# A change to a kernel

A Trainium2 kernel in Tile for eight cores. Each change is traced through the code before it is run; then its result is given, and at the end why.

## The inputs

From the reference program:

~~~python
kernel_name = 'mk_adaln_d1_jaxref_r4_c38039'
~~~

The reference program's inputs, by name, type and shape, before any split over the cores:

~~~text
L0_attn_x: bfloat16 [8, 1024, 256]
L0_attn_W_in: bfloat16 [768, 256]
L0_attn_W_out: bfloat16 [256, 256]
L0_ffn_routing_W: bfloat16 [8, 256]
L0_ffn_expert_bias: bfloat16 [8]
L0_ffn_sW1: bfloat16 [256, 128]
L0_ffn_sb1: bfloat16 [128]
L0_ffn_sW2: bfloat16 [128, 256]
L0_ffn_sb2: bfloat16 [256]
L0_ffn_rW1: bfloat16 [8, 256, 128]
L0_ffn_rb1: bfloat16 [8, 128]
L0_ffn_rW2: bfloat16 [8, 128, 256]
L0_ffn_rb2: bfloat16 [8, 256]
L0_c: bfloat16 [8, 256]
L0_wmod: bfloat16 [256, 1536]
~~~

## The kernel

This version passes the check below.

~~~python
import einops
import numpy as np
import concourse.tile as tile
from concourse import mybir
from concourse.kernels.custom_comms.operand import get_peer_info
from concourse.libnrt import PhysicalAddress
from concourse.replica_groups import logical_to_physical_core_id
F32 = mybir.dt.float32
BF = mybir.dt.bfloat16
F16 = mybir.dt.float16
A = mybir.AluOpType
AF = mybir.ActivationFunctionType
AX = mybir.AxisListType
ET = mybir.EngineType
CORES = ("core_a", "core_b", "hbm")
P = 128
def input_shard_spec():
    return {"L0_attn_x": (CORES, None, None), "L0_c": (CORES, None)}
def _root(arm):
    rank = arm.logical % 8
    root = logical_to_physical_core_id(arm.logical - rank, arm.node_id_4)
    return rank, get_peer_info(arm.pa, PhysicalAddress.from_phys(root % 128, node_id=arm.node_id_4))
def _kappa():
    j = np.arange(6, dtype=np.float32)
    alpha = (j + 1.0) ** (-1.5)
    tail = np.flip(np.cumsum(np.flip(alpha)))
    beta = np.concatenate([np.zeros(1, np.float32), tail[1:]])
    beta = (beta / beta.sum()).astype(np.float64)
    return [float(v) for v in (4 * beta[2], 4 * beta[4], beta[1], 16 * beta[3], beta[5])]
TABLES = {"s": "silu_and_others", "e": "natural_log_exp_and_others"}
class View:
    def __init__(self, lt, idx, chain):
        self.lt, self.idx, self.chain = lt, idx, chain
    def _n(self, f, c):
        return View(self.lt, f(self.idx), self.chain + [c])
    def __getitem__(self, k):
        return self._n(lambda a: a[k], lambda ap: ap[k])
    def rearrange(self, p, **kw):
        return self._n(lambda a: einops.rearrange(a, p, **kw), lambda ap: ap.rearrange(p, **kw))
    def unsqueeze(self, d):
        return self._n(lambda a: np.expand_dims(a, d), lambda ap: ap.unsqueeze(d))
    def to_broadcast(self, s):
        return self._n(lambda a: np.broadcast_to(a, s), lambda ap: ap.to_broadcast(s))
    @property
    def free(self):
        return int(np.prod(self.idx.shape[1:]))
    def span(self):
        i = self.idx
        return int(i.min()), int(i.max())
    def ap(self):
        r = self.lt.base
        for c in self.chain:
            r = c(r)
        return r
class LT:
    def __init__(self, tag, shape, dtype, name):
        self.tag, self.shape, self.dtype, self.name = tag, shape, dtype, name
        self.uses, self.log, self.base, self.slot = [], [], None, None
        n = int(np.prod(shape[1:]))
        self.n = n
        self.bank = 512 if dtype == F32 else 1024
        self.full = np.broadcast_to(np.arange(n, dtype=np.int32).reshape([1] + list(shape[1:])), shape)
    def __getitem__(self, k):
        return View(self, self.full, [])[k]
class Op:
    __slots__ = ("eng", "fn", "cost", "prio", "deps", "lts", "idx", "lat", "start", "end", "ndep", "succ", "tab", "name", "stage", "cols")
class Sched:
    LAT = 0.17
    def __init__(self):
        self.ops, self.tags, self.lts, self.base_prio, self.step = [], {}, [], 0.0, 0.0
        self.lt_psum = set()
    def tag(self, name, pool, bufs, n, dtype, psum=False):
        self.tags[name] = dict(pool=pool, bufs=bufs, n=n, dtype=dtype, psum=psum, tiles=[])
    def tile(self, tag, shape, dtype, name=None, pool=None):
        if tag not in self.tags:
            self.tag(tag, pool, 1, int(np.prod(shape[1:])), dtype)
        lt = LT(tag, list(shape), dtype, name or tag)
        self.lts.append(lt)
        return lt
    stage = None
    def at(self, prio, step=0.01, stage=None):
        self.stage = stage or prio
        self.base_prio, self.step = prio, step
    def add(self, eng, fn, cost, reads, writes, lat=None, name=None):
        o = Op()
        o.eng, o.fn, o.cost, o.lat = eng, fn, cost, self.LAT if lat is None else lat
        o.tab = None
        o.name, o.stage = name, self.stage
        o.prio = self.base_prio
        self.base_prio += self.step
        o.idx = len(self.ops)
        deps, lts = {}, []
        for v, w in [(v, False) for v in reads] + [(v, True) for v in writes]:
            lo, hi = v.span()
            for j, l2, h2, w2 in v.lt.log:
                if (w or w2) and lo <= h2 and l2 <= hi and j != o.idx:
                    deps[j] = deps.get(j, False) or w2
                elif w and w2 and eng == "PE" and self.ops[j].eng == "PE" and lo // v.lt.bank == l2 // v.lt.bank:
                    deps[j] = True
            if v.lt not in lts:
                lts.append(v.lt)
        for v, w in [(v, False) for v in reads] + [(v, True) for v in writes]:
            lo, hi = v.span()
            v.lt.log.append((o.idx, lo, hi, w))
        for t in lts:
            t.uses.append(o.idx)
        o.deps, o.lts = deps, lts
        self.ops.append(o)
        return o
    TICK = 3.413
    FILL = 1e9
    SWITCH = 0.5
    def count(self, t, cols):
        k = int(t / self.TICK)
        self.ticks[k] = self.ticks.get(k, 0) + cols
        self.cols.append((t, cols))
    def window(self, t):
        return sum(c for u, c in self.cols[-60:] if u > t - self.TICK)
    def pe_time(self, t, cols):
        warm = self.ticks.get(int(t / self.TICK) - 1, 0) >= 3060
        return cols / (1950.0 if warm else 1200.0)
    def schedule(self):
        self.ticks, self.cols, self.table = {}, [], None
        for o in self.ops:
            o.end = None
        ops = self.ops
        for o in ops:
            o.succ, o.ndep = [], len(o.deps)
        for o in ops:
            for j in o.deps:
                ops[j].succ.append(o.idx)
        remaining = {id(t): len(t.uses) for t in self.lts}
        slots = {n: [0.0] * t["bufs"] for n, t in self.tags.items()}
        efree, ready, order = {}, {}, []
        avail = {}
        for o in ops:
            if o.ndep == 0:
                avail[o.idx] = 0.0
        hold = {n: [None] * t["bufs"] for n, t in self.tags.items()}
        left = len(ops)
        queue = {n: [] for n in self.tags}
        for t in self.lts:
            if t.uses:
                queue[t.tag].append(t)
        for q in queue.values():
            q.sort(key=lambda t: ops[t.uses[0]].prio)
        def head(n):
            q = queue[n]
            while q[0].slot is not None:
                q.pop(0)
            return q[0]
        while left:
            best = None
            per = {}
            for i, rt in avail.items():
                o = ops[i]
                s = max(rt, efree.get(o.eng, 0.0))
                ok = True
                for t in o.lts:
                    if t.slot is None:
                        fr = [slots[t.tag][k] for k in range(len(slots[t.tag])) if hold[t.tag][k] is None]
                        if not fr or (len(fr) == 1 and head(t.tag) is not t):
                            ok = False
                            break
                        s = max(s, min(fr))
                if ok:
                    if o.tab and o.tab != self.table:
                        s = max(s, efree.get(o.eng, 0.0) + 1.3) + self.SWITCH
                    per.setdefault(o.eng, []).append((s, o.prio, i))
            if not per:
                raise RuntimeError("stuck: " + str([(ops[i].idx, [t.name for t in ops[i].lts]) for i in avail]))
            for e, l in per.items():
                m = min(x[0] for x in l)
                c = min((x for x in l if x[0] <= m + self.EPS), key=lambda x: (x[1], x[0]))
                if best is None or c[0] < best[0]:
                    best = c
            s, _, i = best
            o = ops[i]
            del avail[i]
            for t in o.lts:
                if t.slot is None:
                    k = min((k for k in range(len(slots[t.tag])) if hold[t.tag][k] is None), key=lambda k: slots[t.tag][k])
                    t.slot = k
                    hold[t.tag][k] = t
            if o.tab and o.tab != self.table:
                s -= self.SWITCH
            if o.eng == "PE":
                f = efree.get("PE", 0.0)
                if self.fill_from.end is not None and f < self.fill_from.end + 0.3:
                    f = max(f, self.fill_from.end + 0.3)
                while self.fill_from.end is not None and f + 0.2 < s and self.window(f) < self.FILL:
                    c = self.pe_time(f, 128)
                    self.count(f + c, 96)
                    order.append(None)
                    f += c
                    s = max(s, f)
                o.start = s
                o.end = s + max(self.pe_time(s, o.cost * 1e3), 0.04)
                self.count(o.end, o.cols)
            elif o.tab and o.tab != self.table:
                self.table = o.tab
                order.append(o.tab)
                o.start, o.end = s, s + o.cost
            else:
                o.start, o.end = s, s + o.cost
            efree[o.eng] = o.end
            order.append(o)
            left -= 1
            for t in o.lts:
                remaining[id(t)] -= 1
                if remaining[id(t)] == 0:
                    hold[t.tag][t.slot] = None
                    slots[t.tag][t.slot] = max(ops[u].end + ops[u].lat for u in t.uses)
            for j in o.succ:
                q = ops[j]
                q.ndep -= 1
                if q.ndep == 0:
                    r = 0.0
                    for d, raw in q.deps.items():
                        p = ops[d]
                        if p.eng == q.eng:
                            r = max(r, p.end + (0.0 if p.eng == "PE" else 0.13 if p.lat <= self.LAT else p.lat))
                        else:
                            r = max(r, p.end + p.lat)
                    avail[j] = r
        self.order = order
        self.span = max(o.end for o in order if isinstance(o, Op))
        self.nfill = sum(o is None for o in order)
        return self.span
    def emit(self):
        for n, t in self.tags.items():
            for k in range(t["bufs"]):
                t["tiles"].append(t["pool"].tile([P, t["n"]], t["dtype"], name=f"{n}_{k}"))
        for t in self.lts:
            if t.slot is None:
                continue
            g = self.tags[t.tag]
            b = g["tiles"][t.slot][:]
            if t.dtype != g["dtype"]:
                b = b.bitcast(t.dtype)
            b = b[0 : t.shape[0], 0 : t.n]
            if len(t.shape) > 2:
                names = "abcdef"[: len(t.shape) - 1]
                b = b.rearrange("p (" + " ".join(names) + ") -> p " + " ".join(names), **{c: s for c, s in zip(names, t.shape[1:])})
            t.base = b
        for o in self.order:
            if isinstance(o, str):
                self.load_table(TABLES[o])
            else:
                (o.fn if o else self.filler)()
class Eng:
    def __init__(self, sched, key, obj):
        self._s, self._k, self._o = sched, key, obj
    def __getattr__(self, m):
        def call(*args, **kw):
            views = [a for a in list(args) + list(kw.values()) if isinstance(a, View)]
            out = kw.get("out", args[0] if args else None)
            writes = [out] if isinstance(out, View) else []
            reads = [v for v in views if v is not out]
            cost, lat = _cost(self._k, m, args, kw, out, reads, self._s)
            obj = self._o
            def fn():
                a = [x.ap() if isinstance(x, View) else x for x in args]
                k = {n: (x.ap() if isinstance(x, View) else x) for n, x in kw.items()}
                getattr(obj, m)(*a, **k)
            o = self._s.add(self._k, fn, cost, reads, writes, lat, f"{m}:{out.lt.name if isinstance(out, View) else None}")
            if self._k == "PE":
                mv = args[2] if m == "matmul" else args[1]
                o.cols = (args[2].free if m == "matmul" else out.free) * (4 if mv.lt.dtype == F32 else 1)
            return o
        return call
def _cost(k, m, args, kw, out, reads, sch):
    ps = lambda v: isinstance(v, View) and sch.tags[v.lt.tag]["psum"]
    if m == "dma_start":
        v = out if isinstance(out, View) else reads[0]
        by = v.free * v.idx.shape[0] * (4 if v.lt.dtype == F32 else 2)
        return 0.1 + by / 330e3, 2.0
    n = out.free
    if k == "PE":
        mv = args[2] if m == "matmul" else args[1]
        f4 = mv.lt.dtype == F32
        cols = args[2].free if m == "matmul" else out.free
        c = max(cols, 64) / 1e3
        return (max(0.4, 4 * c) if f4 else c), 0.2
    n = max([n] + [v.free for v in reads if v.idx.shape[0] == out.idx.shape[0]]) if m in ("tensor_reduce", "bn_stats", "max") else n
    anyps = ps(out) or any(ps(v) for v in reads)
    allbf = all(v.lt.dtype in (BF, F16) for v in reads + [out])
    if k == "ACT":
        aps = sum(isinstance(kw.get(q), View) for q in ("scale", "bias"))
        return (0.83 * n + (50 if anyps else 93) + 93 * aps + 60) / 1e3, None
    if k == "DVE":
        if m == "reciprocal":
            r = 6.3
        elif m in ("scalar_tensor_tensor", "tensor_reduce", "bn_stats", "max", "bn_aggr"):
            r = 1.04
        elif anyps:
            r = 1.04
        elif m in ("tensor_tensor", "tensor_sub"):
            r = 0.52 if allbf else 1.04
        else:
            r = 0.26 if allbf else 0.52
        return (r * n + 70) / 1e3, None
    if kw.get("op") == A.pow:
        return 0.35 + 0.16 * n, None
    r = {"tensor_tensor": 2.07 if allbf else 2.24, "tensor_scalar": 3.5, "tensor_copy": 0.95, "memset": 0.95}.get(m, 2.2)
    return (r * n + 70) / 1e3, None
OFF = {'A1': -2.01, 'A2': 2.96, 'A3': 11.77, 'F1': 17.9, 'F2': 26.78, 'PER': 8.93, 'S0': -13.23, 'S1': -11.11, 'S2': 10.56, 'S3': 21.31}
def build(ins, outs, nc, consts, send):
    R = Sched()
    R.EPS = 0.05
    sb, ps = "sb", "ps"
    kap = _kappa()
    clip = float(np.float32(1.0 - 1e-6))
    V, S, G, T = (Eng(R, k, o) for k, o in (("DVE", nc.vector), ("ACT", nc.scalar), ("Pool", nc.gpsimd), ("PE", nc.tensor)))
    D = Eng(R, "SP", nc.sync)
    DA = Eng(R, "ACT", nc.scalar)
    for b in range(3):
        R.tag(f"C{b}", ps, 1, 512, F32, psum=True)
    R.tag("p", ps, 3, 512, F32, psum=True)
    R.tag("y", ps, 2, 512, F32, psum=True)
    def w(name, shape, dtype):
        return R.tile(name, shape, dtype, pool=sb)
    def psum(shape, dtype, name, tag="p"):
        return R.tile(tag, shape, dtype, name)
    def many(tag, bufs, shape, dtype):
        R.tag(tag, sb, bufs, int(np.prod(shape[1:])), dtype)
    x = w("x", [P, 8, 256], BF)
    ccol = w("ccol", [P, 2], BF)
    cst = w("cst", [P, 3, P], BF)
    wmod = w("wmod", [P, 2, 1536], BF)
    win = w("win", [P, 6, 256], BF)
    wout = w("wout", [P, 2, 256], BF)
    rwn = w("rwn", [8, 256], BF)
    ebr = w("ebr", [1, 8], BF)
    b1n = w("b1n", [9, P], BF)
    b2n = w("b2n", [9, 256], BF)
    w1 = w("w1", [P, 2, 9, P], BF)
    w2 = w("w2", [P, 9, 256], BF)
    xsrc = ins["L0_attn_x"][:, :, :].rearrange("a (j p) d -> p (a j) d", p=P)
    wms = ins["L0_wmod"][:, :].rearrange("(k p) e -> p k e", p=P)
    wis = ins["L0_attn_W_in"][:, :].rearrange("(t p) d -> p t d", p=P)
    R.at(OFF["S0"], stage="S0")
    D.dma_start(x[:, 0:2, :], xsrc[:, 0:2, :])
    DA.dma_start(ccol[:], ins["L0_c"][:, :].rearrange("a (k p) -> p (a k)", p=P))
    DA.dma_start(cst[:], consts[:, :].rearrange("p (m s) -> p m s", s=P))
    DA.dma_start(wmod[:, :, 0:512], wms[:, :, 0:512])
    D.dma_start(win[:, 0:4, :], wis[:, 0:4, :])
    D.dma_start(win[:, 4:6, :], wis[:, 4:6, :])
    D.dma_start(x[:, 2:4, :], xsrc[:, 2:4, :])
    D.dma_start(wmod[:, :, 512:1536], wms[:, :, 512:1536])
    D.dma_start(wout[:], ins["L0_attn_W_out"][:, :].rearrange("(t p) d -> p t d", p=P))
    D.dma_start(rwn[:], ins["L0_ffn_routing_W"][:, :])
    D.dma_start(ebr[:], ins["L0_ffn_expert_bias"][:].unsqueeze(0))
    D.dma_start(b1n[0:8, :], ins["L0_ffn_rb1"][:, :])
    D.dma_start(b1n[8:9, :], ins["L0_ffn_sb1"][:].unsqueeze(0))
    D.dma_start(b2n[0:8, :], ins["L0_ffn_rb2"][:, :])
    D.dma_start(b2n[8:9, :], ins["L0_ffn_sb2"][:].unsqueeze(0))
    for k in range(2):
        D.dma_start(w1[:, k, 0:8, :], ins["L0_ffn_rW1"][:, k * P : (k + 1) * P, :].rearrange("e p h -> p e h"))
    D.dma_start(w1[:, :, 8, :], ins["L0_ffn_sW1"][:, :].rearrange("(k p) h -> p k h", p=P))
    D.dma_start(w2[:, 0:8, :], ins["L0_ffn_rW2"][:, :, :].rearrange("e h d -> h e d"))
    D.dma_start(w2[:, 8, :], ins["L0_ffn_sW2"][:, :])
    D.dma_start(x[:, 4:8, :], xsrc[:, 4:8, :])
    idb = cst[:, 2, :]
    half = w("half", [P, 2], F32)
    V.memset(half[:, 0:1], -0.5)
    V.memset(half[:, 1:2], 0.5)
    bm1 = w("bm1", [P, 3], F32)
    for n, v in enumerate((-1.0, -2.5, -0.75)):
        V.memset(bm1[:, n : n + 1], v)
    brow = w("brow", [P, 768], F16)
    onesb = w("onesb", [P, P], F16)
    V.memset(brow[:], 0.0)
    V.memset(onesb[:], 0.0)
    V.memset(onesb[0:3, :], 1.0)
    V.memset(onesb[32:35, :], 1.0)
    SA = w("SA", [P, 10, 5, 32], F32)
    V.memset(SA[:, 0:2, :, :], 0.0)
    ones = w("ones", [P, P], F32)
    V.memset(ones[:], 1.0)
    KAP2 = w("KAP2", [P, 2, 5, 16], F32)
    for b in range(5):
        V.memset(KAP2[:, :, b, :], kap[b])
    onesq = ones
    I32 = w("I32", [P, P], F32)
    U32 = w("U32", [P, P], F32)
    L32 = w("L32", [P, P], F32)
    V.tensor_copy(I32[:], idb)
    def split3(dst, src, tmp):
        V.tensor_copy(dst[0], src)
        V.tensor_sub(tmp, src, dst[0])
        V.tensor_copy(dst[1], tmp)
        V.tensor_sub(tmp, tmp, dst[1])
        V.tensor_copy(dst[2], tmp)
    sc = w("sc", [P, 2], F32)
    sc3 = w("sc3", [P, 3, 2], BF)
    tmp2 = w("tmp2", [P, 2], F32)
    S.activation(sc[:], ccol[:], AF.Silu).tab = "s"
    split3([sc3[:, i, :] for i in range(3)], sc[:], tmp2[:])
    modc = w("modc", [P, 10], F32)
    ca1, cb1, sbc = modc[:, 2:4], modc[:, 8:10], modc[:, 6:8]
    def mods(m0, m1):
        mp = psum([P, 10, 3], F32, "mp")
        for m in range(m0, m1):
            for t in range(2):
                for k in range(2):
                    T.matmul(mp[:, 2 * m + t, :], wmod[:, k, m * 256 + t * P : m * 256 + t * P + P], sc3[:, :, k], start=(k == 0), stop=(k == 1))
        V.tensor_reduce(modc[:, 2 * m0 : 2 * m1], mp[:, 2 * m0 : 2 * m1, :], axis=AX.X, op=A.add)
    mods(0, 2)
    V.tensor_scalar(ca1, ca1, 1.0, None, op0=A.add)
    WT = w("WT", [P, 2, 768], BF)
    for k in range(2):
        wtp = psum([P, 512], BF, "wtp")
        for t in range(4):
            T.transpose(wtp[:, t * P : (t + 1) * P], win[:, t, k * P : (k + 1) * P], idb)
        S.activation(WT[:, k, 0:512], wtp[:], AF.Copy, scale=0.25)
    wvp = psum([P, 2, 2, P], BF, "wvp")
    for k in range(2):
        for t in range(2):
            T.transpose(wvp[:, k, t, :], win[:, 4 + t, k * P : (k + 1) * P], idb)
    S.copy(WT[:, :, 512:768], wvp[:].rearrange("p k t q -> p k (t q)"))
    sa3 = w("sa3", [P, 3, 2], BF)
    split3([sa3[:, i, :] for i in range(3)], modc[:, 0:2], tmp2[:])
    for n0, n1 in ((0, 512), (512, 768)):
        brp = psum([3, 512], F32, "brp")
        for k in range(2):
            T.matmul(brp[:, 0 : n1 - n0], sa3[:, :, k], WT[:, k, n0:n1], start=(k == 0), stop=(k == 1))
        S.copy(brow[0:3, n0:n1], brp[:, 0 : n1 - n0])
        V.tensor_tensor(brow[32:35, n0:n1], brp[:, 0 : n1 - n0], brow[0:3, n0:n1], op=A.subtract)
    zz = w("zz", [P, P], BF)
    V.memset(zz[:], 0.0)
    fill_ready = R.ops[-1]
    CB = [R.tile(f"C{b}", [P, 512], F32) for b in range(3)]
    T.matmul(CB[2][:, 416:512], zz[:], zz[:, 0:96], start=True, stop=True, skip_group_check=True)
    fill_ready = R.ops[-1]
    R.at(OFF["S1"], stage="S1")
    V.tensor_copy(U32[:], cst[:, 0, :])
    V.tensor_copy(L32[:], cst[:, 1, :])
    C16 = w("C16", [P, 5, 2, P], F16)
    for b in range(5):
        V.tensor_scalar(C16[:, b, :, :], cst[:, 0:2, :], kap[b], None, op0=A.mult)
    R.at(OFF["S2"], stage="S2")
    mods(2, 5)
    V.tensor_scalar(cb1, cb1, 1.0, None, op0=A.add)
    def gate(dst, src, n, wd):
        a, s = w(f"ga_{n}", [P, wd], F32), w(f"gs_{n}", [P, wd], F32)
        S.activation(a[:], src, AF.Abs)
        V.tensor_scalar(a[:], a[:], 0.25, None, op0=A.max)
        V.tensor_scalar(s[:], src, 0.0, 2.0, op0=A.is_ge, op1=A.mult)
        V.scalar_tensor_tensor(dst, s[:], -1.0, a[:], op0=A.add, op1=A.mult)
    gac = w("gac", [P, 2], F32)
    gate(gac[:], modc[:, 4:6], "a", 2)
    WoG = w("WoG", [P, 2, 256], BF)
    WoT = w("WoT", [P, 2, 256], BF)
    for t in range(2):
        V.tensor_scalar(WoG[:, t, :], wout[:, t, :], gac[:, t : t + 1], None, op0=A.mult)
    wop = psum([P, 2, 256], BF, "wop")
    for c in range(2):
        for t in range(2):
            T.transpose(wop[:, c, t * P : (t + 1) * P], WoG[:, t, c * P : (c + 1) * P], idb)
    S.copy(WoT[:], wop[:])
    rwT = w("rwT", [P, 2, 8], F32)
    rwc = w("rwc", [P, 2, 8], F32)
    rwp = psum([P, 2, 8], BF, "rwp")
    for k in range(2):
        T.transpose(rwp[:, k, :], rwn[:, k * P : (k + 1) * P], idb[0:8, 0:8])
    V.tensor_copy(rwT[:], rwp[:])
    for k in range(2):
        V.tensor_scalar(rwc[:, k, :], rwT[:, k, :], cb1[:, k : k + 1], None, op0=A.mult)
    mnp = psum([P, 8], F32, "mnp")
    for k in range(2):
        T.matmul(mnp[:], ones[:], rwc[:, k, :], start=(k == 0), stop=(k == 1))
    for k in range(2):
        V.scalar_tensor_tensor(rwc[:, k, :], mnp[:], -1.0 / 256, rwc[:, k, :], op0=A.mult, op1=A.add)
    tmp16 = w("tmp16", [P, 2, 8], F32)
    R1 = w("R1", [P, 2, 2, 8], BF)
    R2 = w("R2", [P, 2, 2, 8], BF)
    def split2(dst, src):
        V.tensor_copy(dst[:, :, 0, :], src)
        V.tensor_tensor(tmp16[:], src, dst[:, :, 0, :], op=A.subtract)
        V.tensor_copy(dst[:, :, 1, :], tmp16[:])
    split2(R1, rwc[:])
    WoF = w("WoF", [P, 2, 256], F32)
    V.tensor_copy(WoF[:], WoG[:])
    r2p = psum([P, 2, 8], F32, "r2p")
    for c in range(2):
        for t in range(2):
            T.matmul(r2p[:, c, :], WoF[:, t, c * P : (c + 1) * P], rwc[:, t, :], start=(t == 0), stop=(t == 1))
    r2s = w("r2s", [P, 2, 8], F32)
    V.tensor_copy(r2s[:], r2p[:])
    split2(R2, r2s[:])
    sbb = w("sbb", [P, 2, P], F32)
    for k in range(2):
        V.tensor_scalar(sbb[:, k, :], ones[:], sbc[:, k : k + 1], None, op0=A.mult)
    eb32 = w("eb32", [1, 8], F32)
    V.tensor_copy(eb32[:], ebr[:])
    c8p = psum([P, 8], F32, "c8p")
    for k in range(2):
        T.matmul(c8p[:], sbb[:, k, :], rwT[:, k, :], start=(k == 0), stop=False)
    T.matmul(c8p[:], ones[0:1, :], eb32[:], start=False, stop=True)
    cst8 = w("cst8", [P, 8], F32)
    V.tensor_copy(cst8[:], c8p[:])
    R.at(OFF["S3"], stage="S3")
    scb = w("scb", [P, 3, 2, P], BF)
    for i in range(3):
        for k in range(2):
            V.tensor_scalar(scb[:, i, k, :], ones[:], sc3[:, i, k : k + 1], None, op0=A.mult)
    gp = psum([P, 256], F32, "gp")
    for i in range(3):
        for k in range(2):
            T.matmul(gp[:], scb[:, i, k, :], wmod[:, k, 1280:1536], start=(i + k == 0), stop=(i + k == 3))
    gbr = w("gbr", [P, 256], F32)
    gbb = w("gbb", [P, 256], F32)
    S.copy(gbr[:], gp[:])
    gate(gbb[:], gbr[:], "b", 256)
    b1p = psum([P, 16], BF, "b1p")
    b1 = w("b1", [P, 9], F32)
    T.transpose(b1p[:, 0:9], b1n[:], idb[0:9, 0:9])
    V.tensor_copy(b1[:], b1p[:, 0:9])
    b2g = w("b2g", [P, 256], BF)
    V.memset(b2g[:], 0.0)
    V.tensor_tensor(b2g[0:9, :], b2n[:], gbb[0:9, :], op=A.mult)
    sel = w("sel", [P, 8, P], BF)
    for e in range(8):
        V.tensor_copy(sel[:, e, :], cst[:, 2, e : e + 1].to_broadcast([P, P]))
    w2g = w("w2g", [P, 9, 256], BF)
    for e in (8, 0, 1, 2, 3, 4, 5, 6, 7):
        G.tensor_tensor(w2g[:, e, :], w2[:, e, :], gbb[:], op=A.mult)
    xT = w("xT", [P, 2, 1024], BF)
    oT = w("oT", [P, 2, 1024], BF)
    Cs = [CB[b // 2][:, (b % 2) * 256 : (b % 2) * 256 + 256] for b in range(5)]
    Cd = CB[2][:, 256:416]
    many("st", 2, [P, 2, 6], F32)
    many("mv", 2, [P, 2, 2], F32)
    many("rr", 2, [P, 2], F32)
    many("hn", 2, [P, 512], F32)
    many("hi", 2, [P, 512], F16)
    many("lo", 2, [P, 512], F16)
    many("B", 2, [P, 5120], F32)
    many("Z", 1, [P, 1024], F32)
    many("um", 1, [P, 1024], F32)
    many("vb", 2, [P, 512], BF)
    many("Pv", 3, [P, 2560], BF)
    many("H", 3, [P, 512], F32)
    many("Sq", 2, [P, 160], F32)
    many("Qp", 2, [P, 2560], BF)
    many("dn", 2, [P, 160], F32)
    many("rd", 2, [P, 32], F32)
    many("o", 2, [P, 512], BF)
    many("r2", 2, [P, 2], F32)
    many("nm2", 2, [P, 2], F32)
    many("h2", 2, [P, 512], BF)
    many("h2T", 2, [P, 512], BF)
    many("sm", 6, [P, 16], F32)
    many("mx", 2, [P, 16], F32)
    cfxs = [w(f"cfx{n}", [P, 2, P], BF) for n in range(2)]
    for q in cfxs:
        V.memset(q[:], 0.0)
        V.memset(q[:, :, 8:9], 1.0)
    many("cfT", 2, [P, 256], BF)
    many("hd", 5, [P, 512], BF)
    many("mine", 2, [P, 512], BF)
    st8 = {}
    def stats(src, st, mv, t):
        V.bn_stats(st[:, t, :], src)
        V.bn_aggr(mv[:, t, :], st[:, t, :])
    def rsqrt(dst_, var, n):
        V.tensor_scalar(dst_, var, 1e-5, None, op0=A.add)
        G.tensor_tensor(dst_, dst_, half[:, 0:1].to_broadcast([P, n]), op=A.pow)
    fl = dict(skip_group_check=True)
    def A1(i):
        d = st8.setdefault(i, {})
        st = R.tile("st", [P, 2, 6], F32)
        mv = R.tile("mv", [P, 2, 2], F32)
        rr = R.tile("rr", [P, 2], F32)
        hn = R.tile("hn", [P, 2, 256], F32)
        hi = R.tile("hi", [P, 2, 256], F16)
        lo = R.tile("lo", [P, 2, 256], F16)
        for t in range(2):
            stats(x[:, 2 * i + t, :], st, mv, t)
        rsqrt(rr[:], mv[:, :, 1], 2)
        for t in range(2):
            V.tensor_scalar(hn[:, t, :], x[:, 2 * i + t, :], mv[:, t, 0:1], rr[:, t : t + 1], op0=A.subtract, op1=A.mult)
        hT = psum([P, 2, 256], F32, "hT")
        for t in range(2):
            for k in range(2):
                T.transpose(hT[:, k, t * P : (t + 1) * P], hn[:, t, k * P : (k + 1) * P], I32[:])
        for k in range(2):
            S.activation(hi[:, k, :], hT[:, k, :], AF.Copy, scale=ca1[:, k : k + 1])
            V.scalar_tensor_tensor(lo[:, k, :], hT[:, k, :], ca1[:, k : k + 1], hi[:, k, :], op0=A.mult, op1=A.subtract)
        d.update(hi=hi, lo=lo)
    def A2(i):
        d = st8[i]
        hi, lo = d["hi"], d["lo"]
        B = R.tile("B", [P, 5, 2, 512], F32)
        Z = R.tile("Z", [P, 2, 512], F32)
        um = R.tile("um", [P, 2, 512], F32)
        vb = R.tile("vb", [P, 2, 256], BF)
        for t in range(2):
            ts = slice(t * P, (t + 1) * P)
            qk = psum([P, 512], F32, "qk")
            T.matmul(qk[:], onesb[:], brow[:, 0:512], start=True, stop=False)
            for k in range(2):
                T.matmul(qk[:], hi[:, k, ts], WT[:, k, 0:512], start=False, stop=False)
                T.matmul(qk[:], lo[:, k, ts], WT[:, k, 0:512], start=False, stop=(k == 1))
            V.tensor_scalar(B[:, 2, t, :], qk[:], clip, -clip, op0=A.min, op1=A.max)
            S.activation(B[:, 0, t, :], B[:, 2, t, :], AF.Square)
        vp = psum([P, 2, 256], F32, "vp")
        for t in range(2):
            ts = slice(t * P, (t + 1) * P)
            T.matmul(vp[:, t, :], onesb[:], brow[:, 512:768], start=True, stop=False)
            for k in range(2):
                T.matmul(vp[:, t, :], hi[:, k, ts], WT[:, k, 512:768], start=False, stop=(k == 1))
        S.copy(vb[:], vp[:])
        S.activation(um[:], B[:, 0, :, :], AF.Identity, bias=bm1[:, 2:3])
        S.activation(Z[:], B[:, 0, :, :], AF.Square, scale=4.0, bias=bm1[:, 1:2])
        S.activation(B[:, 1, :, :], B[:, 0, :, :], AF.Square, scale=2.0, bias=bm1[:, 0:1])
        G.tensor_tensor(B[:, 3, :, :], um[:], B[:, 2, :, :], op=A.mult)
        V.scalar_tensor_tensor(B[:, 4, :, :], Z[:], -1.25, B[:, 2, :, :], op0=A.add, op1=A.mult)
        Pv = R.tile("Pv", [P, 5, 2, 256], BF)
        sl = slice(2 + 2 * i, 4 + 2 * i)
        for b in (2, 0, 1, 3, 4):
            if b < 2:
                V.scalar_tensor_tensor(Pv[:, b, :, :], B[:, b, :, 256:512], -0.5, vb[:], op0=A.add, op1=A.mult)
            else:
                G.tensor_tensor(Pv[:, b, :, :], B[:, b, :, 256:512], vb[:], op=A.mult)
            H = R.tile("H", [P, 64, 8], F32)
            B4 = B[:, b, :, :].rearrange("p t (h d) -> p (t h) d", d=16)
            G.tensor_tensor(H[:], B4[:, :, 0:8], B4[:, :, 8:16], op=A.add)
            V.tensor_reduce(SA[:, sl, b, :], H[:].rearrange("p (t h) d -> p t h d", t=2), axis=AX.X, op=A.add)
            if b < 2:
                V.tensor_scalar(SA[:, sl, b, :], SA[:, sl, b, :], -8.0, None, op0=A.add)
        Sq = R.tile("Sq", [P, 2, 5, 16], F32)
        G.tensor_tensor(Sq[:], SA[:, sl, :, 0:16], KAP2[:], op=A.mult)
        d.update(B=B, Pv=Pv, Sq=Sq)
    def XT(i):
        xp = psum([P, 2, 256], BF, "xTp")
        for k in range(2):
            for t in range(2):
                T.transpose(xp[:, k, t * P : (t + 1) * P], x[:, 2 * i + t, k * P : (k + 1) * P], idb)
        S.copy(xT[:, :, i * 256 : i * 256 + 256], xp[:])
    def A3(i):
        d = st8[i]
        B, Pv, Sq = d["B"], d["Pv"], d["Sq"]
        Qp = R.tile("Qp", [P, 2, 5, 256], BF)
        Sks = lambda a: SA[:, a : a + 2, :, 16:32]
        for t in range(2):
            j = 2 * i + t
            prev = (lambda b: Pv[:, b, 0, :]) if t else (lambda b: st8[i - 1]["Pv"][:, b, 1, :])
            for b in range(5):
                if j:
                    T.matmul(Cs[b], C16[:, b, 1, :], prev(b), start=False, stop=False, **fl)
                T.matmul(Cs[b], C16[:, b, 0, :], Pv[:, b, t, :], start=(j == 0 and b % 2 == 0), stop=True, **fl)
            V.scalar_tensor_tensor(Qp[:, t, 0:2, :], B[:, 0:2, t, 0:256], -0.5, CB[0][:].rearrange("p (b d) -> p b d", b=2), op0=A.add, op1=A.mult)
            V.tensor_tensor(Qp[:, t, 2:4, :], B[:, 2:4, t, 0:256], CB[1][:].rearrange("p (b d) -> p b d", b=2), op=A.mult)
            V.tensor_tensor(Qp[:, t, 4, :], B[:, 4, t, 0:256], Cs[4], op=A.mult)
        if i:
            T.matmul(Cd, L32[:], Sks(2 * i), start=False, stop=False, **fl)
        T.matmul(Cd, onesq[:], Sks(2 * i + 1), start=False, stop=False, **fl)
        T.matmul(Cd, U32[:], Sks(2 * i + 2), start=False, stop=True, **fl)
        dn = R.tile("dn", [P, 2, 5, 16], F32)
        V.tensor_tensor(dn[:], Sq[:], Cd.rearrange("p (t b h) -> p t b h", t=2, h=16), op=A.mult)
        rd = R.tile("rd", [P, 2, 16], F32)
        V.tensor_reduce(rd[:], dn[:].rearrange("p t b h -> p t h b"), axis=AX.X, op=A.add)
        V.tensor_scalar(rd[:], rd[:], 1e-7, None, op0=A.add)
        V.reciprocal(rd[:], rd[:])
        npm = psum([P, 2, 256], F32, "npm")
        for t in range(2):
            for b in range(5):
                T.matmul(npm[:, t, :], idb, Qp[:, t, b, :], start=(b == 0), stop=(b == 4))
        o = R.tile("o", [P, 2, 256], BF)
        V.tensor_tensor(o[:].rearrange("p t (h d) -> p (t h) d", d=16), npm[:].rearrange("p t (h d) -> p (t h) d", d=16), rd[:].rearrange("p t h -> p (t h)").unsqueeze(2).to_broadcast([P, 32, 16]), op=A.mult)
        op = psum([P, 2, 256], BF, "op")
        for c in range(2):
            for t in range(2):
                T.transpose(op[:, c, t * P : (t + 1) * P], o[:, t, c * P : (c + 1) * P], idb)
        S.copy(oT[:, :, i * 256 : i * 256 + 256], op[:])
    def F1(i):
        d = st8[i]
        y = psum([P, 2, 256], F32, "y", tag="y")
        T.matmul(y[:].rearrange("p t d -> p (t d)"), idb, x[:, 2 * i : 2 * i + 2, :].rearrange("p t d -> p (t d)"), start=True, stop=False, **fl)
        for t in range(2):
            gs = slice((2 * i + t) * P, (2 * i + t + 1) * P)
            for c in range(2):
                T.matmul(y[:, t, :], oT[:, c, gs], WoT[:, c, :], start=False, stop=(c == 1), **fl)
        st2 = R.tile("st", [P, 2, 6], F32)
        mv2 = R.tile("mv", [P, 2, 2], F32)
        r2 = R.tile("r2", [P, 2], F32)
        nm2 = R.tile("nm2", [P, 2], F32)
        h2 = R.tile("h2", [P, 2, 256], BF)
        h2T = R.tile("h2T", [P, 2, 256], BF)
        lg = R.tile("sm", [P, 2, 8], F32, "lg")
        ab = R.tile("sm", [P, 2, 8], F32, "ab")
        cf = R.tile("sm", [P, 2, 8], F32, "cf")
        mx = R.tile("mx", [P, 2, 8], F32, "mx")
        cfx = cfxs[i % 2]
        for t in range(2):
            stats(y[:, t, :], st2, mv2, t)
        rsqrt(r2[:], mv2[:, :, 1], 2)
        V.scalar_tensor_tensor(nm2[:], mv2[:, :, 0], -1.0, r2[:], op0=A.mult, op1=A.mult)
        for t in range(2):
            S.activation(h2[:, t, :], y[:, t, :], AF.Identity, scale=r2[:, t : t + 1], bias=nm2[:, t : t + 1])
        lgp = psum([P, 2, 8], F32, "lgp")
        for t in range(2):
            gs = slice((2 * i + t) * P, (2 * i + t + 1) * P)
            n = 0
            for m, Rr in ((xT, R1), (oT, R2)):
                for k in range(2):
                    for s in range(2):
                        T.matmul(lgp[:, t, :], m[:, k, gs], Rr[:, k, s, :], start=(n == 0), stop=(n == 7))
                        n += 1
        for t in range(2):
            V.scalar_tensor_tensor(lg[:, t, :], lgp[:, t, :], r2[:, t : t + 1], cst8[:], op0=A.mult, op1=A.add)
        def softplus_tail():
            a, l = ab[:].ap(), lg[:].ap()
            nc.scalar.activation(a, l, AF.Abs)
            nc.scalar.activation(a, a, AF.Exp, scale=-1.0)
            nc.scalar.activation(a, a, AF.Ln, bias=1.0)
        R.add("ACT", softplus_tail, 0.5, [lg[:]], [ab[:]]).tab = "e"
        V.scalar_tensor_tensor(cf[:], lg[:], 1e-35, ab[:], op0=A.max, op1=A.add)
        def sqrt_tail():
            c = cf[:].ap()
            nc.scalar.activation(c, c, AF.Ln)
            nc.scalar.activation(c, c, AF.Exp, scale=0.5)
        R.add("ACT", sqrt_tail, 0.35, [cf[:]], [cf[:]]).tab = "e"
        for t in range(2):
            V.max(mx[:, t, :], lg[:, t, :])
            V.scalar_tensor_tensor(cfx[:, t, 0:8], lg[:, t, :], mx[:, t, 1:2], cf[:, t, :], op0=A.is_ge, op1=A.mult)
        hq = psum([P, 2, 256], BF, "hq")
        for k in range(2):
            for t in range(2):
                T.transpose(hq[:, k, t * P : (t + 1) * P], h2[:, t, k * P : (k + 1) * P], idb)
        for k in range(2):
            S.activation(h2T[:, k, :], hq[:, k, :], AF.Identity, scale=cb1[:, k : k + 1], bias=sbc[:, k : k + 1])
        cfT = R.tile("cfT", [P, 256], BF)
        ctp = psum([P, 256], BF, "ctp")
        for t in range(2):
            T.transpose(ctp[:, t * P : (t + 1) * P], cfx[:, t, :], idb)
        V.tensor_copy(cfT[:], ctp[:])
        d.update(h2T=h2T, cfT=cfT, y=y)
    def F2(i):
        d = st8[i]
        h2T, cfT, y = d["h2T"], d["cfT"], d["y"]
        for e0 in (8, 0, 2, 4, 6):
            es = [8] if e0 == 8 else [e0, e0 + 1]
            hpp = psum([P, 2, 256], F32, "hpp")
            hd = R.tile("hd", [P, 2, 256], BF)
            for n, e in enumerate(es):
                for k in range(2):
                    T.matmul(hpp[:, n, :], w1[:, k, e, :], h2T[:, k, :], start=(k == 0), stop=(k == 1))
            for n, e in enumerate(es):
                S.activation(hd[:, n, :], hpp[:, n, :], AF.Silu, bias=b1[:, e : e + 1]).tab = "s"
            if e0 < 8:
                cbp = psum([P, 2, 256], F32, "cbp")
                for n, e in enumerate(es):
                    T.matmul(cbp[:, n, :], sel[:, e, :], cfT[:], start=True, stop=True)
                V.tensor_tensor(hd[:], hd[:], cbp[:], op=A.mult)
            for n, e in enumerate(es):
                for t in range(2):
                    T.matmul(y[:, t, :], hd[:, n, t * P : (t + 1) * P], w2g[:, e, :], start=False, stop=(e == 7), **fl)
            if e0 == 8:
                for t in range(2):
                    T.matmul(y[:, t, :], cfT[:, t * P : (t + 1) * P], b2g[:], start=False, stop=False, **fl)
        mine = R.tile("mine", [P, 2, 256], BF)
        S.copy(mine[:], y[:])
        R.add("Pool", lambda: send(i, mine[:].ap()), 0.5, [mine[:]], [])
    def filler():
        nc.tensor.matmul(CB[2][:, 416:512].ap(), zz[:].ap(), zz[:, 0:96].ap(), start=False, stop=True, skip_group_check=True)
    R.load_table = nc.scalar.preload_act_table_set
    R.filler, R.fill_from = filler, fill_ready
    for i in range(4):
        b = i * OFF["PER"]
        R.at(b + OFF["A1"], stage=f"A1{i}")
        A1(i)
        R.at(b + OFF["A2"], stage=f"A2{i}")
        A2(i)
        XT(i)
        R.at(b + OFF["A3"], stage=f"A3{i}")
        A3(i)
        R.at(b + OFF["F1"], stage=f"F1{i}")
        F1(i)
        R.at(b + OFF["F2"], stage=f"F2{i}")
        F2(i)
    return R
def kernel(tc: tile.TileContext, ins: dict, outs: list) -> None:
    nc = tc.nc
    upper = np.triu(np.ones((P, P)))
    c = np.concatenate([upper, 1.0 - upper, np.eye(P)], axis=1)
    consts = nc.inline_tensor(c.astype(mybir.dt.np(BF)), name="tri")
    dst = outs[0][:, :, :].rearrange("r (j p) d -> p r j d", p=P)
    with tc.sbuf_pool(name="sb", bufs=1) as sb, tc.psum_pool(name="ps", bufs=1) as ps:
        every = sb.tile([P, 7, 8, 256], BF, name="every")
        with tc.collective(replica_groups=[list(range(8))], shared_outs=[every[:]], sems=4) as cc:
            first = [True]
            def send(i, mine):
                js = (2 * i, 2 * i + 1)
                for arm in tc.SwitchCoreId([ET.Pool, ET.SP], n=256):
                    rank, pi = _root(arm)
                    if rank:
                        cc.remote_dma(every[:, rank - 1, js[0] : js[1] + 1, :], mine, remote_sem=cc.sems[i], pid=pi.peer_pid, routing_id=pi.peer_routing_id, dma_engine_mask=pi.peer_dma_mask)
                    else:
                        if first[0]:
                            cc.wait_entry_barrier(synchronizes=[])
                        nc.sync.dma_start(out=dst[:, 0, js[0] : js[1] + 1, :], in_=mine)
                        cc.wait_inc(cc.sems[i], 3 * 16 + 4 * 8, acquire=[every[:, :, js[0] : js[1] + 1, :]])
                        for j in js:
                            nc.sync.dma_start(out=dst[:, 1:8, j, :], in_=every[:, :, j, :])
                first[0] = False
            R = build(ins, outs, nc, consts, send)
            for t in R.tags.values():
                t["pool"] = ps if t["psum"] else sb
            R.schedule()
            with tc.manual_schedule():
                R.emit()
~~~

## The check

Each version is built for the chip and then run in the instruction-level simulator with its race detector on. The run must end, and the outputs must be finite and agree with the reference within bounds. A version can fail by a data race, a semaphore race, a deadlock, NaN or inf, wrong values, a read of memory that it has not written, or a refusal by the build. The simulator fills memory that was never written with NaN and refuses most reads of bytes that still belong to an earlier tile. Tile gives a tile its slot at its first write; tiles of one tag take their slots in the order in which the code first writes them, while other ready work may be reordered; a deadlock over slots is found when the kernel is built.

## Change 1, to the kernel above

~~~diff
--- before.py
+++ after.py
@@ -304,7 +304,11 @@
         return 0.35 + 0.16 * n, None
     r = {"tensor_tensor": 2.07 if allbf else 2.24, "tensor_scalar": 3.5, "tensor_copy": 0.95, "memset": 0.95}.get(m, 2.2)
     return (r * n + 70) / 1e3, None
-OFF = {'A1': -2.01, 'A2': 2.96, 'A3': 11.77, 'F1': 17.9, 'F2': 26.78, 'PER': 8.93, 'S0': -13.23, 'S1': -11.11, 'S2': 10.56, 'S3': 21.31}
+OFF = {"PER": 8.93, "S0": -13.23, "S1": -11.11, "S2": 10.56, "S3": 21.31}
+for _s, _v in {"A1": -2.01, "A2": 2.96, "A3": 11.77, "F1": 17.9, "F2": 26.78}.items():
+    for _i in range(4):
+        OFF[f"{_s}{_i}"] = _v
+MODE = {"Pv": "DDGGG", "Sm": "HHHHH", "hn": "D"}
 def build(ins, outs, nc, consts, send):
     R = Sched()
     R.EPS = 0.05
@@ -365,22 +369,22 @@
     half = w("half", [P, 2], F32)
     V.memset(half[:, 0:1], -0.5)
     V.memset(half[:, 1:2], 0.5)
-    bm1 = w("bm1", [P, 3], F32)
-    for n, v in enumerate((-1.0, -2.5, -0.75)):
+    bm1 = w("bm1", [P, 4], F32)
+    for n, v in enumerate((-1.0, -2.5, -0.75, -0.5)):
         V.memset(bm1[:, n : n + 1], v)
     brow = w("brow", [P, 768], F16)
     onesb = w("onesb", [P, P], F16)
-    V.memset(brow[:], 0.0)
-    V.memset(onesb[:], 0.0)
-    V.memset(onesb[0:3, :], 1.0)
-    V.memset(onesb[32:35, :], 1.0)
+    G.memset(onesb[:], 0.0)
+    G.memset(onesb[0:3, :], 1.0)
+    G.memset(onesb[32:35, :], 1.0)
+    G.memset(brow[:], 0.0)
     SA = w("SA", [P, 10, 5, 32], F32)
-    V.memset(SA[:, 0:2, :, :], 0.0)
+    G.memset(SA[:, 0:2, :, :], 0.0)
     ones = w("ones", [P, P], F32)
     V.memset(ones[:], 1.0)
     KAP2 = w("KAP2", [P, 2, 5, 16], F32)
     for b in range(5):
-        V.memset(KAP2[:, :, b, :], kap[b])
+        G.memset(KAP2[:, :, b, :], kap[b])
     onesq = ones
     I32 = w("I32", [P, P], F32)
     U32 = w("U32", [P, P], F32)
@@ -434,11 +438,11 @@
     T.matmul(CB[2][:, 416:512], zz[:], zz[:, 0:96], start=True, stop=True, skip_group_check=True)
     fill_ready = R.ops[-1]
     R.at(OFF["S1"], stage="S1")
-    V.tensor_copy(U32[:], cst[:, 0, :])
-    V.tensor_copy(L32[:], cst[:, 1, :])
+    G.tensor_copy(U32[:], cst[:, 0, :])
+    G.tensor_copy(L32[:], cst[:, 1, :])
     C16 = w("C16", [P, 5, 2, P], F16)
     for b in range(5):
-        V.tensor_scalar(C16[:, b, :, :], cst[:, 0:2, :], kap[b], None, op0=A.mult)
+        S.activation(C16[:, b, :, :], cst[:, 0:2, :], AF.Copy, scale=kap[b])
     R.at(OFF["S2"], stage="S2")
     mods(2, 5)
     V.tensor_scalar(cb1, cb1, 1.0, None, op0=A.add)
@@ -501,10 +505,12 @@
     cst8 = w("cst8", [P, 8], F32)
     V.tensor_copy(cst8[:], c8p[:])
     R.at(OFF["S3"], stage="S3")
+    scf = w("scf", [P, 3, 2], F32)
+    V.tensor_copy(scf[:], sc3[:])
     scb = w("scb", [P, 3, 2, P], BF)
     for i in range(3):
         for k in range(2):
-            V.tensor_scalar(scb[:, i, k, :], ones[:], sc3[:, i, k : k + 1], None, op0=A.mult)
+            S.activation(scb[:, i, k, :], ones[:], AF.Copy, scale=scf[:, i, k : k + 1])
     gp = psum([P, 256], F32, "gp")
     for i in range(3):
         for k in range(2):
@@ -518,11 +524,11 @@
     T.transpose(b1p[:, 0:9], b1n[:], idb[0:9, 0:9])
     V.tensor_copy(b1[:], b1p[:, 0:9])
     b2g = w("b2g", [P, 256], BF)
-    V.memset(b2g[:], 0.0)
+    G.memset(b2g[:], 0.0)
     V.tensor_tensor(b2g[0:9, :], b2n[:], gbb[0:9, :], op=A.mult)
     sel = w("sel", [P, 8, P], BF)
     for e in range(8):
-        V.tensor_copy(sel[:, e, :], cst[:, 2, e : e + 1].to_broadcast([P, P]))
+        G.tensor_copy(sel[:, e, :], cst[:, 2, e : e + 1].to_broadcast([P, P]))
     w2g = w("w2g", [P, 9, 256], BF)
     for e in (8, 0, 1, 2, 3, 4, 5, 6, 7):
         G.tensor_tensor(w2g[:, e, :], w2[:, e, :], gbb[:], op=A.mult)
@@ -533,6 +539,8 @@
     many("st", 2, [P, 2, 6], F32)
     many("mv", 2, [P, 2, 2], F32)
     many("rr", 2, [P, 2], F32)
+    many("nm", 2, [P, 2], F32)
+    many("Kb", 2, [P, 512], BF)
     many("hn", 2, [P, 512], F32)
     many("hi", 2, [P, 512], F16)
     many("lo", 2, [P, 512], F16)
@@ -555,8 +563,8 @@
     many("mx", 2, [P, 16], F32)
     cfxs = [w(f"cfx{n}", [P, 2, P], BF) for n in range(2)]
     for q in cfxs:
-        V.memset(q[:], 0.0)
-        V.memset(q[:, :, 8:9], 1.0)
+        G.memset(q[:], 0.0)
+        G.memset(q[:, :, 8:9], 1.0)
     many("cfT", 2, [P, 256], BF)
     many("hd", 5, [P, 512], BF)
     many("mine", 2, [P, 512], BF)
@@ -579,8 +587,14 @@
         for t in range(2):
             stats(x[:, 2 * i + t, :], st, mv, t)
         rsqrt(rr[:], mv[:, :, 1], 2)
-        for t in range(2):
-            V.tensor_scalar(hn[:, t, :], x[:, 2 * i + t, :], mv[:, t, 0:1], rr[:, t : t + 1], op0=A.subtract, op1=A.mult)
+        if MODE["hn"] == "A":
+            nm = R.tile("nm", [P, 2], F32)
+            V.scalar_tensor_tensor(nm[:], mv[:, :, 0], -1.0, rr[:], op0=A.mult, op1=A.mult)
+        for t in range(2):
+            if MODE["hn"] == "A":
+                S.activation(hn[:, t, :], x[:, 2 * i + t, :], AF.Identity, scale=rr[:, t : t + 1], bias=nm[:, t : t + 1])
+            else:
+                V.tensor_scalar(hn[:, t, :], x[:, 2 * i + t, :], mv[:, t, 0:1], rr[:, t : t + 1], op0=A.subtract, op1=A.mult)
         hT = psum([P, 2, 256], F32, "hT")
         for t in range(2):
             for k in range(2):
@@ -620,14 +634,24 @@
         Pv = R.tile("Pv", [P, 5, 2, 256], BF)
         sl = slice(2 + 2 * i, 4 + 2 * i)
         for b in (2, 0, 1, 3, 4):
-            if b < 2:
+            if MODE["Pv"][b] == "A":
+                Kb = R.tile("Kb", [P, 2, 256], BF)
+                if b < 2:
+                    S.activation(Kb[:], B[:, b, :, 256:512], AF.Identity, bias=bm1[:, 3:4])
+                else:
+                    S.copy(Kb[:], B[:, b, :, 256:512])
+                V.tensor_tensor(Pv[:, b, :, :], Kb[:], vb[:], op=A.mult)
+            elif b < 2:
                 V.scalar_tensor_tensor(Pv[:, b, :, :], B[:, b, :, 256:512], -0.5, vb[:], op0=A.add, op1=A.mult)
             else:
-                G.tensor_tensor(Pv[:, b, :, :], B[:, b, :, 256:512], vb[:], op=A.mult)
-            H = R.tile("H", [P, 64, 8], F32)
+                (G if MODE["Pv"][b] == "G" else V).tensor_tensor(Pv[:, b, :, :], B[:, b, :, 256:512], vb[:], op=A.mult)
             B4 = B[:, b, :, :].rearrange("p t (h d) -> p (t h) d", d=16)
-            G.tensor_tensor(H[:], B4[:, :, 0:8], B4[:, :, 8:16], op=A.add)
-            V.tensor_reduce(SA[:, sl, b, :], H[:].rearrange("p (t h) d -> p t h d", t=2), axis=AX.X, op=A.add)
+            if MODE["Sm"][b] == "H":
+                H = R.tile("H", [P, 64, 8], F32)
+                G.tensor_tensor(H[:], B4[:, :, 0:8], B4[:, :, 8:16], op=A.add)
+                V.tensor_reduce(SA[:, sl, b, :], H[:].rearrange("p (t h) d -> p t h d", t=2), axis=AX.X, op=A.add)
+            else:
+                V.tensor_reduce(SA[:, sl, b, :], B[:, b, :, :].rearrange("p t (h d) -> p t h d", d=16), axis=AX.X, op=A.add)
             if b < 2:
                 V.tensor_scalar(SA[:, sl, b, :], SA[:, sl, b, :], -8.0, None, op0=A.add)
         Sq = R.tile("Sq", [P, 2, 5, 16], F32)
@@ -736,7 +760,7 @@
         ctp = psum([P, 256], BF, "ctp")
         for t in range(2):
             T.transpose(ctp[:, t * P : (t + 1) * P], cfx[:, t, :], idb)
-        V.tensor_copy(cfT[:], ctp[:])
+        S.copy(cfT[:], ctp[:])
         d.update(h2T=h2T, cfT=cfT, y=y)
     def F2(i):
         d = st8[i]
@@ -755,31 +779,35 @@
                 for n, e in enumerate(es):
                     T.matmul(cbp[:, n, :], sel[:, e, :], cfT[:], start=True, stop=True)
                 V.tensor_tensor(hd[:], hd[:], cbp[:], op=A.mult)
-            for n, e in enumerate(es):
-                for t in range(2):
+            for n, e, t in [(n, e, t) for n, e in enumerate(es) for t in range(2)] if e0 < 6 or i < 3 else [(0, 6, 0), (1, 7, 0), (0, 6, 1), (1, 7, 1)]:
                     T.matmul(y[:, t, :], hd[:, n, t * P : (t + 1) * P], w2g[:, e, :], start=False, stop=(e == 7), **fl)
             if e0 == 8:
                 for t in range(2):
                     T.matmul(y[:, t, :], cfT[:, t * P : (t + 1) * P], b2g[:], start=False, stop=False, **fl)
         mine = R.tile("mine", [P, 2, 256], BF)
-        S.copy(mine[:], y[:])
-        R.add("Pool", lambda: send(i, mine[:].ap()), 0.5, [mine[:]], [])
+        if i < 3:
+            S.copy(mine[:], y[:])
+            R.add("Pool", lambda: send(2 * i, 2, mine[:].ap()), 0.5, [mine[:]], [])
+        else:
+            for t in range(2):
+                S.copy(mine[:, t, :], y[:, t, :])
+                R.add("Pool", lambda t=t: send(2 * i + t, 1, mine[:, t : t + 1, :].ap()), 0.5, [mine[:, t : t + 1, :]], [])
     def filler():
         nc.tensor.matmul(CB[2][:, 416:512].ap(), zz[:].ap(), zz[:, 0:96].ap(), start=False, stop=True, skip_group_check=True)
     R.load_table = nc.scalar.preload_act_table_set
     R.filler, R.fill_from = filler, fill_ready
     for i in range(4):
         b = i * OFF["PER"]
-        R.at(b + OFF["A1"], stage=f"A1{i}")
+        R.at(b + OFF[f"A1{i}"], stage=f"A1{i}")
         A1(i)
-        R.at(b + OFF["A2"], stage=f"A2{i}")
+        R.at(b + OFF[f"A2{i}"], stage=f"A2{i}")
         A2(i)
         XT(i)
-        R.at(b + OFF["A3"], stage=f"A3{i}")
+        R.at(b + OFF[f"A3{i}"], stage=f"A3{i}")
         A3(i)
-        R.at(b + OFF["F1"], stage=f"F1{i}")
+        R.at(b + OFF[f"F1{i}"], stage=f"F1{i}")
         F1(i)
-        R.at(b + OFF["F2"], stage=f"F2{i}")
+        R.at(b + OFF[f"F2{i}"], stage=f"F2{i}")
         F2(i)
     return R
 def kernel(tc: tile.TileContext, ins: dict, outs: list) -> None:
@@ -790,22 +818,22 @@
     dst = outs[0][:, :, :].rearrange("r (j p) d -> p r j d", p=P)
     with tc.sbuf_pool(name="sb", bufs=1) as sb, tc.psum_pool(name="ps", bufs=1) as ps:
         every = sb.tile([P, 7, 8, 256], BF, name="every")
-        with tc.collective(replica_groups=[list(range(8))], shared_outs=[every[:]], sems=4) as cc:
-            first = [True]
-            def send(i, mine):
-                js = (2 * i, 2 * i + 1)
+        with tc.collective(replica_groups=[list(range(8))], shared_outs=[every[:]], sems=5) as cc:
+            first = [0]
+            def send(j0, n, mine):
+                c = first[0]
+                first[0] += 1
                 for arm in tc.SwitchCoreId([ET.Pool, ET.SP], n=256):
                     rank, pi = _root(arm)
                     if rank:
-                        cc.remote_dma(every[:, rank - 1, js[0] : js[1] + 1, :], mine, remote_sem=cc.sems[i], pid=pi.peer_pid, routing_id=pi.peer_routing_id, dma_engine_mask=pi.peer_dma_mask)
+                        cc.remote_dma(every[:, rank - 1, j0 : j0 + n, :], mine, remote_sem=cc.sems[c], pid=pi.peer_pid, routing_id=pi.peer_routing_id, dma_engine_mask=pi.peer_dma_mask)
                     else:
-                        if first[0]:
+                        if c == 0:
                             cc.wait_entry_barrier(synchronizes=[])
-                        nc.sync.dma_start(out=dst[:, 0, js[0] : js[1] + 1, :], in_=mine)
-                        cc.wait_inc(cc.sems[i], 3 * 16 + 4 * 8, acquire=[every[:, :, js[0] : js[1] + 1, :]])
-                        for j in js:
+                        nc.sync.dma_start(out=dst[:, 0, j0 : j0 + n, :], in_=mine)
+                        cc.wait_inc(cc.sems[c], 3 * 16 + 4 * 8, acquire=[every[:, :, j0 : j0 + n, :]])
+                        for j in range(j0, j0 + n):
                             nc.sync.dma_start(out=dst[:, 1:8, j, :], in_=every[:, :, j, :])
-                first[0] = False
             R = build(ins, outs, nc, consts, send)
             for t in R.tags.values():
                 t["pool"] = ps if t["psum"] else sb
~~~

### Trace

1. The hunks, in order.
   - `OFF` gets per-block keys `A10`..`F23`, and `MODE` is new.
   - `bm1` widens to [P, 4].
   - The memsets of `onesb`, `brow`, `SA`, `KAP2`, `b2g` and `cfxs`, and the copies to `U32`, `L32` and `sel`, move to Pool.
   - `C16` and `scb` move to ACT, with new `scf` [P, 3, 2] F32.
   - New tags `nm` and `Kb` appear.
   - A1 and A2 get `MODE` branches.
   - `cfT` is copied by ACT.
   - F2's y matmul loop becomes one list with a conditional.
   - `mine` for block 3 goes out in halves.
   - `send` takes (j0, n, mine), a counter picks the semaphore, and `sems=5`.

2. Offsets. Are all keys present? The loop makes `A10`..`A13` through `F20`..`F23`, and the readers use `OFF[f"A1{i}"]` and its siblings for i = 0..3. S0..S3 and PER remain. The values are unchanged.

3. Pool memsets. The operands are SBUF tiles, so the Trainium skill's ban on GpSimd in PSUM is not touched. `onesb` is zeroed, then rows 0..2 and 32..34 are set to 1. Does anything read `brow` before its memset? `S.copy(brow[0:3, ...])` comes later in program order with an overlapping column span. `Sched.add` therefore makes a dependency, and Tile puts a semaphore on the emitted accesses. The start partitions are 0 and 32. This closes.

4. `C16` by ACT reads `cst[:, 0:2, :]` in SBUF and writes F16 with an immediate scale. `scb` uses `scale=scf[:, i, k : k + 1]`, an F32 [P, 1]. `scf` is written first by `V.tensor_copy(scf[:], sc3[:])`, and `sc3` is filled by `split3` in S0. `bm1[:, 3:4]` is memset by the four-value loop. With a bf16 source widened to F32, the values of `scb` are the same as before.

5. `MODE`. "Pv" is "DDGGG". For b = 0 and 1 the test for "A" fails, so the old DVE form runs. For b = 2..4 it is G, so Pool runs as before. "Sm" is all H, and "hn" is "D". `Kb` and `nm` get no tile at all. `emit` still creates two tile objects for each of those tags, but nothing reads them. Growth is small: `nm` 16 bytes, `Kb` 2 KiB, `scf` 24 and `bm1` 4 bytes.

6. `S.copy(cfT[:], ctp[:])`: ACT reads a bf16 PSUM tile and writes SBUF. The PSUM page of the Trainium skill allows reads of any dtype at an element-aligned address.

7. Send counter. Blocks 0..2 call `send(2 * i, 2, ...)`, so c = 0, 1, 2 with j0 = 0, 2, 4. Block 3 calls with j0 = 6 and then 7, so c = 3 and 4, which fits `sems=5`. Could the halves swap? If the schedule emitted them the other way, all cores share the one emitted order, so semaphore and slice still pair. The constant 3 * 16 + 4 * 8 = 80 does not contain n. The partition dimension stays 128. The `t=t` default closes the capture of t, and i belongs to each call of F2.

8. Early half copy. `S.copy(mine[:, 0, :], y[:, 0, :])` reads columns 0..255 of a bank while PE may still have matmuls for columns 256..511. Is that a collision? The emitted accesses are on one tile `y_k`, and Tile serializes a same-bank pair of two engines within a tensor. This question closes by that rule.

9. The y loop. The line reads `for n, e, t in [...] if e0 < 6 or i < 3 else [(0, 6, 0), (1, 7, 0), (0, 6, 1), (1, 7, 1)]`.
   - Trip i = 0, e0 = 8: `i < 3` holds, es = [8], and the pairs are (0, 8, 0), (0, 8, 1). Right.
   - Trip i = 2, e0 = 6: `i < 3` holds, giving (0, 6, 0), (0, 6, 1), (1, 7, 0), (1, 7, 1). Right.
   - Trip i = 3, e0 = 0: `e0 < 6` holds. Right, and likewise for 2 and 4.
   - Trip i = 3, e0 = 6: the literal list. Right.
   - Trip i = 3, e0 = 8: 8 < 6 is false and 3 < 3 is false, so the literal list is taken although es = [8].

10. What that trip does. Only `hd[:, 0, :]` is written, by the Silu over `enumerate([8])`. The matmuls use `hd[:, 0]` with `w2g[:, 6]`, then `hd[:, 1]` with `w2g[:, 7]`. `w2g[:, 8]` is never used for block 3. So the shared expert of the last block is lost and two foreign products are added. Output chunks 6 and 7 are wrong on any schedule.

11. Who wrote `hd[:, 1, :]` in that slot? The tag has 5 slots, and each block uses five `hd` tiles, of which the e0 = 8 tile fills only half 0.
   - The scheduler takes the free slot of least release time, with ties going to the lowest index.
   - In block 0, e0 = 8 takes slot 0. The others take slots 1..4, whose recorded time is still 0.0, even if slot 0 is already released.
   - Release times follow the y matmuls. The e0 = 8 ones have the lowest priority numbers in F2 and need only `w2g[:, 8]`, which Pool makes first, so slot 0 has the earliest release.
   - Block 1's e0 = 8 takes slot 0 again, then 1..4 follow, and the same holds for blocks 2 and 3.

12. Along this rotation `hd_0[:, 1, :]`, columns 256..511, has no writer in the whole kernel. The stationary operand `hd[:, 1, t * P : (t + 1) * P]` at i = 3 then reads never-written SBUF, which the simulator has filled with NaN. `hd_0` is one Tile tile with earlier writes to its other half, so the tile-ownership refusal has no earlier owner to name. The NaN goes into y, `mine` and the output. If the rotation slipped, stale finite hidden values would give wrong numbers instead.

13. Weighing. The wrong branch at i = 3, e0 = 8 is certain. The slot arithmetic makes the unwritten half the likely content, so NaN should appear in the matmul result and onward. A report of the unwritten read itself, or finite wrong values after a different rotation, are the alternatives. The moved memsets, semaphores and split sends show no fault. The forecast is a failure, seen as NaN.

Verdict before the run: it produces NaN or inf (chance of passing: 3 in 100).

### Result

The version read memory that it had not written, or went out of bounds.

~~~text
concourse.bass_interp.WorkerFailure: Worker process crashed during simulation: 2 (exit code 1), 3 (exit code 1), 4 (exit code 1), 5 (exit code 1), 6 (exit code 1), 7 (exit code 1)
Worker 2 raised RuntimeError: Attempt to read data for sbuf tensor hd_0_229 (id: 118) accessed memory that's uninitialized
(The other workers' errors are in this exception's `raised`, and on stderr.)
~~~

## Trying a fix

Steps 9 to 12 of the trace found this fault. The tensor `hd_0_229` of the message is slot 0 of tag `hd`; its half `hd[:, 1, :]` is read in the trip i = 3, e0 = 8, where only half 0 was written. The literal list belongs to e0 = 6 alone.

~~~diff
--- before.py
+++ after.py
@@ -780,5 +780,5 @@
                     T.matmul(cbp[:, n, :], sel[:, e, :], cfT[:], start=True, stop=True)
                 V.tensor_tensor(hd[:], hd[:], cbp[:], op=A.mult)
-            for n, e, t in [(n, e, t) for n, e in enumerate(es) for t in range(2)] if e0 < 6 or i < 3 else [(0, 6, 0), (1, 7, 0), (0, 6, 1), (1, 7, 1)]:
+            for n, e, t in [(n, e, t) for n, e in enumerate(es) for t in range(2)] if e0 != 6 or i < 3 else [(0, 6, 0), (1, 7, 0), (0, 6, 1), (1, 7, 1)]:
                     T.matmul(y[:, t, :], hd[:, n, t * P : (t + 1) * P], w2g[:, e, :], start=False, stop=(e == 7), **fl)
             if e0 == 8:
~~~

With `e0 != 6`, the trip e0 = 8 of block 3 takes the pairs of `es = [8]`, so it reads only the written half of `hd` and uses `w2g[:, 8, :]`. The list for e0 = 6 stays, and each expert is added once. No tile, semaphore or space total changes. The schedule may shift a little. What remains is a second fault hidden behind the first, in the split sends or the five semaphores, whose count of 80 looks right. Chance of passing: 88 in 100.

The patched version passed the check.

The run confirms that with `e0 != 6` the refused read is gone and the outputs agree with the reference; the patched version was not run on a chip. The patch cures the fault: block 3's e0 = 8 trip uses `w2g[:, 8, :]` again, and the reordered list for e0 = 6 stays. It gives up nothing of the change. The split sends and the five semaphores passed along with it, but no run tested them alone.

## Why change 1 failed

The rule that decides is the check's: the simulator refuses a matmul's read of memory that was never written. Before the change, the y loop ran over `enumerate(es)`, the same list that drives the Silu writes, so each half of `hd` that a matmul read had been written in its own trip. The literal list cuts that tie.

A chip would be harmed: the code drops `w2g[:, 8]` for block 3 and adds products with `w2g[:, 6]` and `w2g[:, 7]`, so chunks 6 and 7 are wrong whatever the slot held (not run).

The trace in hindsight. The cause, the tile and the half were right, but the predicted symptom was not: the forecast was NaN, while the result is a refused read. Steps 9 and 10 decided it.

Step 12 is false in "The NaN goes into y, `mine` and the output": the read itself was refused as "uninitialized". Step 13 repeats this in "NaN should appear in the matmul result and onward", with the refusal kept only as an alternative.

Step 11 is false in "need only `w2g[:, 8]`": those matmuls also need `hd` after Silu. The dependencies that `Sched.add` makes between writes of overlapping columns of `y`, with its same-bank PE clause for the other half, and not priority, order them before the later y matmuls. The slot itself, `hd_0`, is confirmed by the message. The split sends, semaphores and moved memsets are in the patched version as well, which passed.

To carry over. When a condition special-cases some trips of a loop, evaluate it for every member of the list, above all where it is an inequality on a list that is not in ascending order, such as `(8, 0, 2, 4, 6)`. For each trip that takes the special form, check that everything its literal indices read has been written by then and is what that trip should use.
